# A change to a kernel

A Trainium2 kernel in raw Bass. Each change is traced through the code before it is run; then its result is given, and at the end why.

## The inputs

From the reference program:

~~~python
kernel_name = 'mk_early_fusion_d1_tok_img768_r4_f5163e'
~~~

The reference program's inputs, by name, type and shape:

~~~text
x: float32 [32, 224, 224, 3]
txt: float32 [32, 77, 192]
L0_tok_W: float32 [768, 192]
L0_tok_b: float32 [192]
L0_tok_class_token: float32 [192]
L0_tok_pos_emb: float32 [197, 192]
L0_attn_f_in: float32 [768, 192]
L0_attn_f_cw: float32 [4, 384]
L0_attn_f_cb: float32 [384]
L0_attn_f_xp: float32 [44, 384]
L0_attn_f_dtw: float32 [384, 12]
L0_attn_f_dtb: float32 [384]
L0_attn_f_Alog: float32 [384, 16]
L0_attn_f_D: float32 [384]
L0_attn_f_out: float32 [192, 384]
L0_attn_b_in: float32 [768, 192]
L0_attn_b_cw: float32 [4, 384]
L0_attn_b_cb: float32 [384]
L0_attn_b_xp: float32 [44, 384]
L0_attn_b_dtw: float32 [384, 12]
L0_attn_b_dtb: float32 [384]
L0_attn_b_Alog: float32 [384, 16]
L0_attn_b_D: float32 [384]
L0_attn_b_out: float32 [192, 384]
L0_attn_ln_g: float32 [192]
L0_attn_ln_b: float32 [192]
L0_ffn_gumbel_weights: float32 [3]
L0_ffn_n1l_g: float32 [192]
L0_ffn_n1l_b: float32 [192]
L0_ffn_n1s_g: float32 [192]
L0_ffn_n1s_b: float32 [192]
L0_ffn_w_qkv: float32 [192, 576]
L0_ffn_w_proj: float32 [192, 192]
L0_ffn_b_proj: float32 [192]
L0_ffn_n2l_g: float32 [192]
L0_ffn_n2l_b: float32 [192]
L0_ffn_n2s_g: float32 [192]
L0_ffn_n2s_b: float32 [192]
L0_ffn_w_fc1: float32 [192, 768]
L0_ffn_b_fc1: float32 [768]
L0_ffn_w_fc2: float32 [768, 192]
L0_ffn_b_fc2: float32 [192]
~~~

## The kernel

This version passes the check below. Parts that the changes do not touch are left out, as marked.

~~~python
from contextlib import ExitStack
import concourse.bass as bass
from concourse import mybir
F32 = mybir.dt.float32
BF16 = mybir.dt.bfloat16
ALU = mybir.AluOpType
ACT = mybir.ActivationFunctionType
AX_X = mybir.AxisListType.X
BATCH = 32
LARGE = BATCH // 2
PATCHES = 196
PD = 768
KP = PD // 128
TXT = 77
T = 1 + PATCHES + TXT
C = 192
CH = C // 2
INNER = 384
IC = INNER // 128
N = 16
EDD = 128 // N
TILES = 8
COLS = 128 // EDD
# ... lines 24 to 27 left out
UNITS = 2 * IC
SCANS = 2 * UNITS
HEADS = 12
HD = C // HEADS
GROUPS = HEADS // 4
QS = (0, 91, 182)
QT = 92
HID = 4 * C
HC = HID // 128
EPS = 1e-5
GAPS = 18
# ... lines 39 to 41 left out
FEAT_W = P_POS + 1 + PATCHES
I_CB, I_D, I_A = TAPS, TAPS + 1, TAPS + 2
INNER_W = I_A + N
def ago(b, m):
    return (b[0], b[1] - m)
def parity(b):
    return b[1] % 2
# ... lines 49 to 54 left out
def at(b, per_batch, n):
    return b[0] * (2 * per_batch) + (b[1] * per_batch + n)
# ... lines 57 to 70 left out
def wait(eng, sem, value):
    if isinstance(value, int) and value <= 0:
        return
    eng.wait_ge(sem, value)
def build(nc, patches, txt, tok_w, feat, w_in, inner, x_proj, dt_w, w_out, w_qk, w_v, w_proj,
          fc1, fc1_b, fc2, gumbel, rows, out):
    with ExitStack() as ctx:
        def sb(name, shape, dt=F32):
            return ctx.enter_context(nc.sbuf_tensor(name, shape, dt))
# ... lines 80 to 82 left out
        feat_s = sb("feat_s", [CH, 2, FEAT_W])
# ... lines 84 to 99 left out
        centre_w = sb("centre_w", [CH, 2, CH])
        v_mask = sb("v_mask", [QT, 3])
        sum_pick = sb("sum_pick", [128, 128])
# ... lines 103 to 112 left out
        xn = [sb(f"xn{i}", [CH, 2, T]) for i in range(2)]
        h2 = [sb(f"h2_{i}", [CH, 2, T]) for i in range(2)]
        res = sb("res", [CH, 2, T])
        cen = sb("cen", [CH, 2, T])
        rstd_a = sb("rstd_a", [CH, T])
        rstd_f = sb("rstd_f", [CH, T])
# ... lines 119 to 127 left out
        yg = sb("yg", [128, UNITS, T])
        qk_0 = sb("qk_0", [128, 2, T])
        v_s = sb("v_s", [QT, 3, HEADS * 2 * HD])
        hid = sb("hid", [128, 3 * HC, T])
        prob_t = hid[0:QT, 0:12, :].rearrange("p (r k) t -> p r k t", r=4)
        qk = [qk_0, hid[:, 12:14, :], hid[:, 14:16, :]]
        neg_max = sb("neg_max", [QT, 2, 3, 128])
        ident_4 = sb("ident_4", [QT, QT])
# ... lines 136 to 142 stand in the diff
        def a_spread(u):
            return yg[:, u, 128:256]
        y_ps = ctx.enter_context(nc.psum_tensor("y_ps", [128, 512], F32))
        b_ps = ctx.enter_context(nc.psum_tensor("b_ps", [128, 512], F32))
        a_ps = ctx.enter_context(nc.psum_tensor("a_ps", [128, 512], F32))
        f_ps = ctx.enter_context(nc.psum_tensor("f_ps", [128, 5, 512], F32))
        dt_rows = nc.dram_tensor("dt_rows", (2, IC, 128, T), F32, kind="Internal").ap()
        dtu_rows = nc.dram_tensor("dtu_rows", (2, IC, 128, T), F32, kind="Internal").ap()
# ... lines 151 to 201 left out
        r_ready = sem("r_ready")
        f_cen = sem("f_cen")
        f_sq = sem("f_sq")
        f_var = sem("f_var")
        f_ln = sem("f_ln")
        f_rstd = sem("f_rstd")
        f_y = sem("f_y")
        f_aff = sem("f_affine")
        h2_tmp = sem("h2_tmp")
        h2_ready = sem("h2_ready")
# ... lines 212 to 222 left out
        av_copied = sem("av_copied")
        osum_mm = sem("o_sums_mm")
        osum_ln = sem("o_sums_ln")
        o_inv = sem("o_sums_inverted")
        o_norm = sem("o_normed")
# ... lines 228 to 233 left out
        mlp_added = sem("mlp_added")
        fin_step = sem("fin_step")
        out_ready = sem("out_ready")
        out_stored = sem("out_stored")
# ... lines 238 to 243 left out
        PARTS = [(0, 3), (3, 6), (6, TILES)]
        CONV_GAPS = ((3, 5, 7), (4, 5, 7))
        XP_GAP = 10
# ... lines 247 to 278 stand in the diff
        def program(step, gaps_loop, front, finish):
            front()
            step((0, 0), None, None, (0, 1))
# ... lines 282 to 294 left out
        def _(sp):
            def load_patches(b):
                wait(sp, a_var, at(b, 1, 0))
# ... lines 298 to 304 stand in the diff
                sp.dma_start(out[number(b)], h2[parity(b)][:, :, :]).then_inc(out_stored, 16)
            def write_rows(b, d, u):
                before = anew(ago(b, 1), SCANS, 6 * d + 2 * u + 2, 40 * b[1] + 30 + 3 * d + u)
                sp.wait_ge(dt_ready, at(b, 6, 3 * d + u + 1))
                wait(sp, exp_done, before)
                sp.dma_start(dt_rows[d, u], dt[:, u, :]).then_inc(dt_stored[u], 16)
                sp.wait_ge(dtu_ready, at(b, 6, 3 * d + u + 1))
                wait(sp, dbu_done, before)
                sp.dma_start(dtu_rows[d, u], dtu[:, u, :]).then_inc(dtu_stored[u], 16)
            def read_half(b, q):
                d, u = q // 6, (q // 2) % IC
                sp.wait_ge(dt_stored[u], at(b, 32, 16 * (d + 1)))
                wait(sp, scan_done, anew(b, SCANS, q - 2, 40 * b[1] + 2 * q + 1))
                sp.dma_start(decay[q % 3][:, :, :], half_unit(dt_rows, q)).then_inc(dt_in[q % 3], 16)
                sp.wait_ge(dtu_stored[u], at(b, 32, 16 * (d + 1)))
                wait(sp, ysum, anew(b, SCANS, q - 3, 40 * b[1] + 2 * q + 2))
                sp.dma_start(hs[q % 4][:, :, :], half_unit(dtu_rows, q)).then_inc(dtu_in[q % 4], 16)
# ... lines 322 to 327 left out
            def front():
                load_patches((0, 0))
                load_txt((0, 0))
                sp.wait_ge(s_cp, 1)
                for dst, src in LOADS:
                    sp.dma_start(dst[tuple(slice(None) for _ in dst.shape)], src).then_inc(s_w, 16)
                first_rows((0, 0))
            def step(b, f, e, a):
                if a is not None:
                    load_patches(a)
# ... lines 338 to 348 stand in the diff
                read_half(b, 7)
                write_rows(b, 1, 2)
                for q in range(8, SCANS):
                    read_half(b, q)
                if a is not None:
                    first_rows(a)
            def finish(f, e):
                store(e[0])
                store(f[0])
                sp.wait_ge(out_stored, at(f[0], 16, 16))
# ... lines 359 to 369 left out
        def _(pe):
            def mean_mm(bank, x, done):
                for i in range(2):
                    mm = pe.matmul(bank[0:CH, 0:T], mean_w[:, :], x[:, i, :], start=(i == 0), stop=(i == 1))
                mm.then_inc(done, 1)
            def sum_states(b, q):
                wait(pe, hc_done, at(b, SCANS, q + 1))
                if q % 2 == 0:
                    wait(pe, gated, at(b, UNITS, q // 2))
                    pe.matmul(y_ps[:, 0:T], d_diag[:, q // 2, :], xc[q // 6][:, (q // 2) % IC, :],
                              start=True, stop=False, skip_group_check=True)
                for v in range(2):
                    for g in range(4):
                        mm = pe.matmul(y_ps[32 * g:32 * g + 32, 0:T], y_pick[:, 2 * (q % 2) + v, :],
# ... lines 384 to 386 left out
            def tok(b, halves):
# ... lines 388 to 390 left out
                for i in halves:
                    for k in range(KP):
                        mm = pe.matmul(a_ps[0:CH, i * PATCHES:(i + 1) * PATCHES],
# ... lines 394 to 405 left out
            def in_proj(b, d, lo, hi):
# ... lines 407 to 409 left out
                for j in range(lo, hi):
                    if j >= 1:
                        pe.wait_ge(xz_copied, at(b, 12, 6 * d + j))
                    for i in range(2):
                        mm = pe.matmul(a_ps[:, 0:T], w_in_s[:, i, d, j * 128:(j + 1) * 128],
                                       xn[parity(b)][:, i, :], start=(i == 0), stop=(i == 1))
                    mm.then_inc(xz_mm, 1)
            def x_proj_mm(b, d):
# ... lines 418 to 421 left out
                for k in range(IC):
                    mm = pe.matmul(a_ps[0:32 + 2 * N, 0:T], x_proj_s[:, d, k, :], xc[d][:, k, :],
                                   start=(k == 0), stop=(k == IC - 1))
                mm.then_inc(xp_mm, 1)
# ... lines 426 to 438 left out
            def b_spread(b, d):
                pe.wait_ge(dtlo_ready, at(b, 2, d + 1))
                wait(pe, dbu_done, at(b, SCANS, 6 * d))
                pe.matmul(b_ps[:, 0:T], spread[32:32 + 2 * N, 0, :], dt_lo[32:32 + 2 * N, :],
                          start=True, stop=True).then_inc(b_mm, 1)
            def out_proj(b, units):
                pe.wait_ge(gated, at(b, UNITS, units[-1] + 1))
                for i in range(2):
                    for u in units:
                        mm = pe.matmul(f_ps[0:CH, 3 + i, 0:T], w_out_s[:, u // IC, u % IC, i * CH:(i + 1) * CH],
# ... lines 449 to 459 stand in the diff
                pe.wait_ge(f_sq, at(f, 3, j + 1))
                mean_mm(f_ps[:, 2, :], sq_f, f_var)
            def qk_mm_one(f, g, s, bank):
# ... lines 463 to 466 left out
                else:
                    pe.wait_ge(qk_copied, at(f, 2 * GROUPS, 2 * g + s))
                for i in range(2):
                    mm = pe.matmul(f_ps[:, bank, 0:T], w_qk_s[:, i, s, g * 128:(g + 1) * 128], cen[:, i, :],
                                   start=(i == 0), stop=(i == 1))
                mm.then_inc(qk_mm, 1)
            def q_with_maxima(f, g):
                pe.wait_ge(nmx_done, at(f, STEPS, 3 * g + 3))
                if g == 0:
                    pe.wait_ge(qk_copied, at(f, 2 * GROUPS, 2 * GROUPS))
                if g == 1:
                    pe.wait_ge(mx_copied, at(f, GROUPS, 1))
                if g == 2:
                    pe.wait_ge(o_norm, at(f, GROUPS, 1))
# ... lines 481 to 484 left out
                for i in range(2):
                    mm = pe.matmul(f_ps[:, 4, 0:T], w_qk_s[:, i, 0, g * 128:(g + 1) * 128], cen[:, i, :],
                                   start=False, stop=(i == 1), skip_group_check=True)
                mm.then_inc(mx_mm, 1)
            def v_mms(f, t):
                if t > 0:
                    pe.wait_ge(v_copied, at(f, 3, t))
                for i in range(2):
                    mm = pe.matmul(f_ps[0:QT, 4, 0:C], cen[:, i, QS[t]:QS[t] + QT], w_v_s[:, i, 0:C],
                                   start=(i == 0), stop=(i == 1))
                mm.then_inc(v_mm, 1)
# ... lines 496 to 499 left out
            def scores(f, g, t):
                pe.wait_ge(qk_copied, at(f, 2 * GROUPS, 2 * g + 2))
# ... lines 502 to 506 left out
            def turned_scores(f, g, t):
                pe.wait_ge(mx_copied, at(f, GROUPS, g + 1))
                after_slot(f, SLOTS.index(("t", g, t)))
                for r in range(4):
                    rows = slice(32 * r, 32 * r + 32)
                    pe.matmul(f_ps[0:QT, r, 0:T], qk[g][rows, 1, QS[t]:QS[t] + QT], qk[g][rows, 0, :],
                              start=True, stop=True).then_inc(tr_mm, 1)
            def av(f, g):
# ... lines 515 to 532 stand in the diff
                    for g in range(GROUPS):
                        mm = pe.matmul(f_ps[0:CH, i, 0:T], w_proj_s[:, g, i * CH:(i + 1) * CH], o_s[:, g, :],
                                       start=(g == 0), stop=(g == GROUPS - 1))
                if small:
                    pe.matmul(f_ps[0:CH, 2, 0:T], w_proj_s[:, 0, 0:CH], o_s[:, 0, :], start=True, stop=False)
                    pe.matmul(f_ps[0:CH, 2, 0:T], w_proj_s[0:64, 1, 0:CH], o_s[0:64, 1, :],
                              start=False, stop=True)
                    mm = pe.matmul(f_ps[0:CH, 3, 0:T], w_proj_s[:, 0, 0:CH], o_s[:, 0, :], start=True, stop=True)
                mm.then_inc(pr_mm, 1)
            def fc1_mms(f, small, group):
                for n, (step, c) in enumerate(FC1_STEPS[small]):
# ... lines 544 to 549 left out
                    for rows, i in FC1_ROWS[small][step]:
                        mm = pe.matmul(f_ps[:, c, 0:T], fc1_s[rows, i, ch * 128:(ch + 1) * 128], cen[rows, i, :],
                                       start=((rows, i) == FC1_ROWS[small][0][0]), stop=(small or i == 1),
                                       skip_group_check=small)
# ... lines 554 to 560 stand in the diff
                        mm = pe.matmul(f_ps[0:CH, VARIANTS[v][2][i], 0:T], fc2_s[:, ch, i * CH:(i + 1) * CH],
                                       hid[:, HC * v + ch, :], start=(ch == 0), stop=(ch == HC - 1))
# ... lines 563 to 575 stand in the diff
                if gap == QK0_GAP:
                    qk_mm_one(f, 0, 0, 0)
                    qk_mm_one(f, 0, 1, 1)
                if gap in Q_GAPS:
# ... lines 580 to 594 stand in the diff
                        scores(f, g, t)
                    else:
                        turned_scores(f, g, t)
                if gap == V_GAPS[2]:
                    v_mms(f, 2)
                if gap in Q_GAPS:
# ... lines 601 to 616 stand in the diff
                    if gap < 2 * IC:
                        in_proj(x, xd, gap, gap + 1)
                if d == 0 and a is not None and gap == 6:
                    tok(a, (0,))
            def fronts_early(b, d, a, gap):
                x, xd = (b, 1) if d == 0 else (a, 0)
                if x is not None and gap == XP_GAP:
# ... lines 624 to 637 left out
            def step(b, f, e, a):
                for d in range(2):
                    for gap in range(GAPS):
                        for part in endings(d, gap, f, e):
# ... lines 642 to 644 left out
                        if gap % 3 == 1:
                            if q >= 0:
                                sum_states(b, q)
                            elif not first(b):
# ... lines 649 to 658 stand in the diff
                pe.wait_ge(s_cp, 5)
                pe.wait_ge(s_c, CONSTS)
                b = (0, 0)
                for u in range(UNITS):
                    pe.wait_ge(s_l, u + 1)
                    mm = pe.matmul(f_ps[:, 0, COLS * u:COLS * (u + 1)], a_spread(u), col_mask,
                                   start=True, stop=True)
                mm.then_inc(s_lm, 1)
# ... lines 667 to 670 left out
                x_proj_mm(b, 0)
                for j in range(IC):
                    dt_mm(b, 0, j)
# ... lines 674 to 681 stand in the diff
                        sum_states(f[0], SCANS - 1)
                    fine_early(*f, gap)
                    fine_late(*f, gap)
            program(step, pe.Fori, front, finish)
        @block.scalar
        def _(act):
            def exps(b, q, lo, hi):
                d, u, half = q // 6, (q // 2) % IC, q % 2
                dec = decay[q % 3]
                if lo == 0:
                    act.wait_ge(dt_in[q % 3], at(b, 64, 16 * (q // 3) + 16))
                    t = 0 if d == 0 else T - 1
                    act.activation(dec[:, :, t:t + 1], zero_c[:, 0:1].unsqueeze(1).broadcast_to([128, TILES, 1]),
                                   ACT.Copy).then_inc(edge, 1)
                for k in range(lo, hi):
                    t = slice(1, T) if d == 0 else slice(0, T - 1)
                    e = act.activation(dec[:, k, t], dec[:, k, t], ACT.Exp,
                                       scale=a_cols[:, d * IC + u, TILES * half + k:TILES * half + k + 1])
                if hi == TILES:
                    e.then_inc(exp_done, 1)
            def squares(x, out, ready, value, done):
                act.wait_ge(ready, value)
                act.activation(out, x, ACT.Square).then_inc(done, 1)
            def rstd(bank, out, ready, value, ln_sem, ln_value, done):
                act.wait_ge(ready, value)
                act.activation(out[:, :], bank, ACT.Ln, bias=eps_c[0:CH, 0:1]).then_inc(ln_sem, 1)
                act.wait_ge(ln_sem, ln_value)
                act.activation(out[:, :], out[:, :], ACT.Exp, scale=-0.5).then_inc(done, 1)
            def xz_copy(b, d, lo, hi):
                for j in range(lo, hi):
                    act.wait_ge(xz_mm, at(b, 12, 6 * d + j + 1))
                    if j == 0:
                        wait(act, conv_tap, at(b, 24, 12 * d))
# ... lines 715 to 743 left out
            def rstd_twice(f):
                act.wait_ge(f_var, at(f, 3, 2))
                act.activation(rstd_f[:, :], f_ps[0:CH, 2, 0:T], ACT.Ln, bias=eps_c[0:CH, 0:1]).then_inc(f_ln, 1)
# ... lines 747 to 749 left out
                act.activation(rstd_f[:, :], rstd_f[:, :], ACT.Exp, scale=-0.5).then_inc(f_rstd, 1)
                act.wait_ge(f_ln, at(f, 4, 3))
                act.activation(rstd_n, rstd_n, ACT.Exp, scale=-0.5).then_inc(f_rstd, 1)
            def q_copy(f, g, bank):
                act.wait_ge(qk_mm, at(f, 2 * GROUPS, 2 * g + 1))
                wait(act, tr_mm, at(f, 4 * STEPS, 0))
                act.activation(qk[g][:, 0, :], f_ps[:, bank, 0:T], ACT.Copy, scale=-HD ** -0.5).then_inc(qk_copied, 1)
            def k_copy(f, g, bank):
                act.wait_ge(qk_mm, at(f, 2 * GROUPS, 2 * g + 2))
                act.activation(qk[g][:, 1, :], f_ps[:, bank, 0:T], ACT.Identity, bias=k_one[:, 0:1])\
                    .then_inc(qk_copied, 1)
            def maxima_copy(f, g):
                act.wait_ge(mx_mm, at(f, GROUPS, g + 1))
                act.wait_ge(sc_mm, at(f, 4 * STEPS, 12 * g + 12))
                act.activation(qk[g][:, 0, :], f_ps[:, 4, 0:T], ACT.Copy, scale=HD ** -0.5).then_inc(mx_copied, 1)
            def v_copy(f, t):
                act.wait_ge(v_mm, at(f, 3, t + 1))
                if t == 0:
                    wait(act, av_mm, at(f, GROUPS, 0))
                act.activation(v_s[:, t, :].rearrange("p (h c) -> p h c", c=2 * HD)[:, :, 0:HD],
                               f_ps[0:QT, 4, 0:C].rearrange("p (h c) -> p h c", c=HD), ACT.Copy,
                               scale=v_mask[:, t:t + 1]).then_inc(v_copied, 1)
            def softmax_exp(f, g, t):
                act.wait_ge(tr_mm, at(f, 4 * STEPS, 4 * (3 * g + t) + 4))
                if t == 0:
                    wait(act, av_mm, at(f, GROUPS, g))
                act.activation(prob_t[:, :, t, :], f_ps[0:QT, 0:4, 0:T], ACT.Exp).then_inc(pexp, 1)
            def av_copy(f, g):
# ... lines 778 to 789 stand in the diff
                    ch = 3 * group + c
                    act.activation(hid[:, HC * (2 - step if small else 0) + ch, :], f_ps[:, c, 0:T], ACT.Identity,
                                   bias=fc1_b_s[:, ch:ch + 1]).then_inc(fc1_copied, 1)
            def gelus(f, small):
                act.wait_ge(fc1_copied, mlp_at(f, small, 3 * HC if small else HC))
                for v in range(3 if small else 1):
# ... lines 796 to 801 stand in the diff
                    if j == 1:
                        rstd_twice(f)
                    else:
                        rstd(f_ps[0:CH, 2, 0:T], rstd_f, f_var, at(f, 3, j + 1), f_ln, at(f, 4, 2 * j if j else 1), f_rstd)
                if gap == V_GAPS[1]:
# ... lines 807 to 836 stand in the diff
                    gelus(f, small)
            def fronts(b, d, a, gap):
                x, xd = (b, 1) if d == 0 else (a, 0)
                if x is not None:
# ... lines 841 to 846 left out
                    if gap in DT_GAPS:
                        dt_parts(x, xd, DT_GAPS.index(gap))
                    if gap == C_GAP:
                        c_copy(x, xd)
                if d == 0 and a is not None and gap == 9:
                    rstd(a_ps[0:CH, 0:T], rstd_a, a_var, at(a, 1, 1), a_ln, at(a, 1, 1), a_rstd)
            def fronts_late(b, d, a, gap):
                if d == 0 and a is not None and gap == 8:
                    squares(xn[parity(a)][:, :, :], sq_a, a_cen, at(a, 1, 1), a_sq)
# ... lines 856 to 861 stand in the diff
                            exps(b, q, lo, hi)
                        elif a is not None:
                            exps(a, 0, lo, hi)
                        for part in endings(d, gap, f, e):
# ... lines 866 to 868 left out
                        for part in endings(d, gap, f, e):
                            fine_late(*part)
            def front():
# ... lines 872 to 875 left out
                act.activation(inner_s[:, :, :, I_A:I_A + N], inner_s[:, :, :, I_A:I_A + N], ACT.Exp).then_inc(s_ca, 1)
                b = (0, 0)
                squares(xn[0][:, :, :], sq_a, a_cen, 1, a_sq)
# ... lines 879 to 883 left out
                    dt_parts(b, 0, j)
                c_copy(b, 0)
# ... lines 886 to 895 stand in the diff
        @block.vector
        def _(dve):
            def input_product(b, q):
# ... lines 899 to 901 left out
                dve.tensor_tensor(x[:, :, :], x[:, :, :], b_ps[:, 0:T].unsqueeze(1).broadcast_to([128, TILES, T]),
                                  ALU.mult).then_inc(dbu_done, 1)
            def scan(b, q):
# ... lines 905 to 911 left out
                dve.tensor_tensor_scan(i, a, i, 0.0, ALU.mult, ALU.add).then_inc(scan_done, 1)
            def output_product(b, q):
# ... lines 914 to 916 left out
                dve.tensor_tensor(x[:, :, :], x[:, :, :], c_s[d][:, :].unsqueeze(1).broadcast_to([128, TILES, T]),
                                  ALU.mult).then_inc(hc_done, 1)
            def gate_unit(b, u):
                d, j = u // IC, u % IC
                dve.wait_ge(ysum, at(b, SCANS, 2 * u + 2))
                if u == 0:
                    wait(dve, out_mm, at(b, 1, 0))
                dve.tensor_tensor(yg[:, u, :], y_ps[:, 0:T], zs[d][:, j, :], ALU.mult).then_inc(gated, 1)
            def centre(x, out, bank, ready, value, done):
                dve.wait_ge(ready, value)
                dve.tensor_tensor(out[:, :, :], x[:, :, :], bank.unsqueeze(1).broadcast_to([CH, 2, T]),
                                  ALU.subtract).then_inc(done, 1)
            def scale_by(out, x, r, ready, value, done):
                dve.wait_ge(ready, value)
                dve.tensor_tensor(out[:, :, :], x, r[:, :].unsqueeze(1).broadcast_to([CH, 2, T]),
                                  ALU.mult).then_inc(done, 1)
            def affine(f, j, small):
                g = (P_N1LG, P_N1SG, P_N2LG, P_N2SG)[2 * j + small]
                dve.wait_ge(f_y, at(f, 4, 3 + j))
# ... lines 936 to 946 left out
            def conv(b, d, js):
                for k in range(TAPS):
                    for j in js:
# ... lines 950 to 952 left out
                        if k == 0:
                            dve.wait_ge(xz_copied, at(b, 12, 6 * d + j + 1))
                            dve.tensor_scalar(xc[d][:, j, :], xi[:, j, t:t + T], w, inner_s[:, d, j, I_CB:I_CB + 1],
                                              ALU.mult, ALU.add).then_inc(conv_tap, 1)
                        else:
                            dve.wait_ge(conv_tap, at(b, 24, 12 * d + before + 1))
                            dve.scalar_tensor_tensor(out=xc[d][:, j, :], in0=xi[:, j, t:t + T], scalar=w,
                                                     in1=xc[d][:, j, :], op0=ALU.mult, op1=ALU.add)\
                                .then_inc(conv_tap, 1)
            def dt_sum(b, d, j):
                dve.wait_ge(sp_ln, at(b, 6, 3 * d + j + 1))
                dve.wait_ge(dtv_relu, at(b, 6, 3 * d + j + 1))
                dve.tensor_tensor(dt[:, j, :], dt[:, j, :], dtu[:, j, :], ALU.add).then_inc(dt_ready, 1)
                dve.wait_ge(dt_ready, at(b, 6, 3 * d + j + 1))
                dve.wait_ge(silu_done, at(b, 4, 2 * d + 2))
# ... lines 968 to 986 stand in the diff
                wait(dve, mx_mm, at(f, GROUPS, 1 if g == 2 else 0))
                dve.tensor_reduce(neg_max[:, g % 2, t, :].rearrange("p (r c) -> p r c", r=4)[:, :, HD],
# ... lines 989 to 995 stand in the diff
            def add_biased(bank, i, p, added):
                dve.scalar_tensor_tensor(out=res[:, i, :], in0=f_ps[0:CH, bank, 0:T], scalar=feat_s[:, i, p:p + 1],
                                         in1=res[:, i, :], op0=ALU.add, op1=ALU.add).then_inc(added, 1)
            def add_bias_sum(i, j, added):
                dve.tensor_scalar(res[:, i, :], res[:, i, :], bias_sum[:, i, j:j + 1], None, ALU.add)\
# ... lines 1001 to 1016 left out
            def add_mlp(f, small):
                dve.wait_ge(fc2_mm, variant_at(f, small, 1))
                if small:
                    add_gated(slice(0, 2), slice(0, 2), 0, mlp_added, 2)
                else:
                    for i in range(2):
                        add_biased(i, i, P_BFC2, mlp_added)
            def last_sum(f, small):
                start = uneven(f, small, 0, 4, 0)
# ... lines 1026 to 1066 stand in the diff
                if x is not None:
                    if gap in CONV_GAPS[d]:
                        conv(x, xd, (CONV_GAPS[d].index(gap),))
                    if gap - 1 in DT_GAPS:
                        dt_sum(x, xd, DT_GAPS.index(gap - 1))
                if d == 0 and a is not None:
                    if gap == 7:
                        tok_add(a)
                    if gap == 8:
                        centre(h[parity(a)], xn[parity(a)], a_ps[0:CH, 0:T], a_mean, at(a, 1, 1), a_cen)
                    if gap == 10:
                        scale_by(xn[parity(a)], xn[parity(a)][:, :, :], rstd_a, a_rstd, at(a, 1, 1), xn_ready)
            def step(b, f, e, a):
# ... lines 1080 to 1085 stand in the diff
                            elif not first(b):
                                output_product(ago(b, 1), SCANS - 1)
                        if gap % 3 == 1:
# ... lines 1089 to 1102 left out
            def front():
                dve.memset(mean_w[:, :], 1.0 / C).then_inc(s_c, 1)
# ... lines 1105 to 1110 left out
                for i in range(2):
                    for c in range(2):
                        dve.tensor_tensor(h[c][:, i, 0:1], feat_s[:, i, P_CLS:P_CLS + 1],
                                          feat_s[:, i, P_POS:P_POS + 1], ALU.add).then_inc(s_c, 1)
                    dve.tensor_scalar(feat_s[:, i, P_POS + 1:FEAT_W], feat_s[:, i, P_POS + 1:FEAT_W],
                                      feat_s[:, i, P_TOKB:P_TOKB + 1], None, ALU.add).then_inc(s_c, 1)
                dve.memset(gate[2 * C // 6:CH, 2:3], 0.0).then_inc(s_c, 1)
                dve.wait_ge(s_c, 13)
                dve.tensor_reduce(gate_sum[:, 0:1], gate[:, 0:3], AX_X, ALU.add).then_inc(s_c, 1)
# ... lines 1120 to 1164 left out
                dve.tensor_copy(sum_pick[:, :].rearrange("p (r c) -> p r c", r=4),
                                ident[:, :].rearrange("p (r c) -> p r c", r=4)[:, :, HD:HD + 1]
                                .broadcast_to([128, 4, 2 * HD])).then_inc(s_c, 1)
                for t in range(3):
                    dve.tensor_copy(v_s[:, t, :].rearrange("p (h c) -> p h c", c=2 * HD)[:, :, HD:2 * HD],
                                    v_mask[:, t:t + 1].unsqueeze(1).broadcast_to([QT, HEADS, HD])).then_inc(s_c, 1)
                dve.tensor_tensor(centre_w[:, 0, :], ident[0:CH, 0:CH], mean_w[:, :], ALU.subtract).then_inc(s_c, 1)
                dve.tensor_scalar(centre_w[:, 1, :], mean_w[:, :], -1.0, None, ALU.mult).then_inc(s_c, 1)
                for i in range(2):
                    for j, p in enumerate((P_BPROJ, P_BFC2)):
                        dve.tensor_tensor(bias_sum[:, i, j:j + 1], feat_s[:, i, p:p + 1], gate_sum[:, i:i + 1],
                                          ALU.mult).then_inc(s_c, 1)
# ... lines 1177 to 1179 left out
                for u in range(UNITS):
                    dve.tensor_tensor(a_spread(u).rearrange("p (n e) -> p n e", n=N),
                                      inner_s[:, u // IC, u % IC, I_A:I_A + N].unsqueeze(2).broadcast_to([128, N, EDD]),
                                      dd_mask.unsqueeze(1).broadcast_to([128, N, EDD]), ALU.mult).then_inc(s_l, 1)
                tok_add(b)
                centre(h[0], xn[0], a_ps[0:CH, 0:T], a_mean, 1, a_cen)
                dve.wait_ge(s_lm, 1)
                dve.tensor_scalar(a_cols[:, :, :], f_ps[:, 0, 0:UNITS * COLS].rearrange("p (u c) -> p u c", c=COLS),
                                  -1.0, None, ALU.mult).then_inc(s_ac, 1)
                scale_by(xn[0], xn[0][:, :, :], rstd_a, a_rstd, 1, xn_ready)
                conv(b, 0, (0, 1, 2))
                for j in range(IC):
# ... lines 1192 to 1204 stand in the diff
    import numpy as np
    import concourse.bacc as bacc
    from concourse.bass_utils import run_bass_kernel_spmd as run
# ... lines 1208 to 1255 left out
    rows = nc.dram_tensor("bc_rows", (2, 2 * N, T), F32, kind="Internal").ap()
# ... lines 1257 to 1260 left out
~~~

## The check

Each version is built for the chip and then run in the instruction-level simulator with its race detector on. The run must end, and the outputs must be finite and agree with the reference within bounds. A version can fail by a data race, a semaphore race, a deadlock, NaN or inf, wrong values, a read of memory that it has not written, or a refusal by the build. The simulator fills memory that was never written with NaN and refuses most reads of bytes that still belong to an earlier tile. The race detector takes semaphore waits and drains, with what follows from them, as order. Queue order serves between TensorE's matmuls and transposes, except in the row-tile case below; on another engine it does not order a compute instruction's write after an earlier compute instruction's read, whatever the distance. It also counts as data races, when nothing orders them, two engines on one PSUM bank and 32-partition quadrant, reads included; two matmuls from different row tiles of one tiling mode into one bank and quadrant; and two Pool instructions in which different Q7 cores both read or both write the same 16 partitions, the cores being counted from each operand's start partition. A wait on an engine's compute instruction covers its earlier compute instructions. Most reads of SBUF or PSUM bytes last written under another tensor's name are refused, padding included.

## Change 1, to the kernel above

~~~diff
--- before.py
+++ after.py
@@ -136,7 +136,7 @@
         k_one = sb("k_one", [128, 1])
         o_s = sb("o_s", [128, GROUPS, T])
         sq_a = xp[0:CH, 0:3, :].rearrange("p a t -> p (a t)")[:, 0:2 * T].rearrange("p (a t) -> p a t", a=2)
-        sq_f = hid[0:CH, 0:2, :]
+        sq_f = sb("sq_f", [CH, 2, T])[:, :, :]
         rstd_n = hid[0:CH, 16, :]
         pick_dd, dd_mask, col_mask = yg[:, 0, 0:8], yg[:, 0, 8:16], yg[:, 0, 16:32]
         turned_w = hid[:, 0:6, :].rearrange("p a t -> p (a t)")
@@ -247,32 +247,37 @@
         DT_GAPS = (11, 12, 13)
         C_GAP = 14
         B_GAP = 15
-        CENTRE_GAPS = (5, 7, 32)
-        VAR_GAPS = (6, 8, 33)
-        QK0_GAP = 9
-        V_GAPS = (9, 10, 10)
-        Q_GAPS = (11, 12)
+        RESIDUAL_GAP = 4
+        CENTRE_GAPS = (5, 8, 35)
+        VAR_GAPS = (6, 9, 36)
+        SCALE_GAPS = (7, 10, 37)
+        CENTRE_BANKS = (3, 3, 0)
+        QK0_GAP = 11
+        V_GAPS = (11, 12, 12)
+        Q_GAPS = (13, 14)
         STEPS = 3 * GROUPS
         SLOTS = [("s", 0, 0), ("s", 0, 1), ("s", 0, 2), ("s", 1, 0), ("t", 0, 0), ("s", 1, 1), ("t", 0, 1),
                  ("s", 1, 2), ("t", 0, 2), ("s", 2, 0), ("t", 1, 0), ("s", 2, 1), ("t", 1, 1), ("s", 2, 2),
                  ("t", 1, 2), ("t", 2, 0), ("t", 2, 1), ("t", 2, 2)]
-        SLOT_GAP = 10
-        MAX_GAPS = (13, 18, 24)
-        AV_GAPS = (19, 25, 28)
-        SUM_GAPS = (20, 26, 28)
-        NORM_GAPS = (21, 27, 29)
-        PROJ_GAP = 30
-        FC1_GAPS = (34, 35)
-        GELU_GAP = 36
-        FC2_GAPS = (37, 38)
-        VARIANTS = [(CH, 2, (0, 1)), (CH, 1, (2,)), (C // 3, 1, (0,))]
+        SLOT_GAP = 12
+        MAX_GAPS = (15, 20, 26)
+        AV_GAPS = (21, 27, 30)
+        SUM_GAPS = (22, 28, 31)
+        NORM_GAPS = (24, 30, 33)
+        AV_BANKS, SUM_BANKS = (4, 4, 0), (4, 4, 1)
+        PROJ_GAP = 33
+        FC1_GAPS = (38, 39)
+        GELU_GAP = 40
+        FC2_GAPS = (41, 42)
+        LAST = 45 - 2 * GAPS
+        VARIANTS = [(CH, 2, (0, 1)), (CH, 1, (0,)), (C // 3, 1, (1,))]
         FC1_ROWS = {False: [[(slice(0, CH), 0), (slice(0, CH), 1)]],
                     True: [[(slice(0, C // 3), 0)], [(slice(C // 3, CH), 0)], [(slice(0, CH), 1)]]}
         FC1_STEPS = {small: [(step, c) for step in range(len(FC1_ROWS[small])) for c in range(3)]
                      for small in (False, True)}
         block = ctx.enter_context(nc.Block())
         def endings(d, gap, f, e):
-            if d == 0 and gap <= 4 and e is not None:
+            if d == 0 and gap <= LAST and e is not None:
                 yield (*e, 2 * GAPS + gap)
             if f is not None:
                 yield (*f, d * GAPS + gap)
@@ -298,7 +303,7 @@
                 wait(sp, tok_mm, at(b, 1, 0))
                 sp.dma_start(xp[:, :, :], patches[number(b)]).then_inc(s_x, 16)
             def load_txt(b):
-                wait(sp, h2_ready, at(ago(b, 1), 1, 0))
+                wait(sp, h2_tmp, at(ago(b, 1), 2, 0))
                 sp.dma_start(h[parity(b)][:, :, 1 + PATCHES:T], txt[number(b)]).then_inc(s_txt[parity(b)], 16)
             def store(b):
                 sp.wait_ge(out_ready, at(b, 1, 1))
@@ -338,11 +343,11 @@
                 read_half(b, 2)
                 read_half(b, 3)
                 read_half(b, 4)
-                if e is not None:
-                    store(e[0])
                 if a is not None:
                     load_txt(a)
                 read_half(b, 5)
+                if e is not None:
+                    store(e[0])
                 write_rows(b, 1, 0)
                 read_half(b, 6)
                 write_rows(b, 1, 1)
@@ -449,11 +454,11 @@
                                        yg[:, u, :], start=(u == 0), stop=(u == UNITS - 1))
                 if units[-1] == UNITS - 1:
                     mm.then_inc(out_mm, 1)
-            def f_centre_mm(x, ready, value):
+            def f_centre_mm(bank, x, ready, value):
                 pe.wait_ge(ready, value)
                 for o in range(2):
                     for i in range(2):
-                        mm = pe.matmul(f_ps[0:CH, o, 0:T], centre_w[:, int(i != o), :], x[:, i, :],
+                        mm = pe.matmul(f_ps[0:CH, bank + o, 0:T], centre_w[:, int(i != o), :], x[:, i, :],
                                        start=(i == 0), stop=(i == 1))
                 mm.then_inc(f_cen, 1)
             def f_var_mm(f, j):
@@ -515,18 +520,17 @@
                 pe.wait_ge(pexp, at(f, STEPS, 3 * g + 3))
                 if g < GROUPS - 1:
                     pe.wait_ge(mx_copied, at(f, GROUPS, g + 2))
-                else:
-                    pe.wait_ge(o_norm, at(f, GROUPS, g))
                 for k in range(3):
                     for r in range(4):
                         hd = 4 * g + r
-                        mm = pe.matmul(f_ps[32 * r:32 * r + 32, 4, 0:T], v_s[:, k, hd * 2 * HD:(hd + 1) * 2 * HD],
+                        mm = pe.matmul(f_ps[32 * r:32 * r + 32, AV_BANKS[g], 0:T], v_s[:, k, hd * 2 * HD:(hd + 1) * 2 * HD],
                                        prob_t[:, r, k, :], start=(k == 0), stop=(k == 2),
                                        skip_group_check=True)
                 mm.then_inc(av_mm, 1)
             def spread_sums(f, g):
                 pe.wait_ge(av_copied, at(f, GROUPS, g + 1))
-                pe.matmul(f_ps[:, 4, 0:T], sum_pick[:, :], o_s[:, g, :], start=True, stop=True).then_inc(osum_mm, 1)
+                pe.matmul(f_ps[:, SUM_BANKS[g], 0:T], sum_pick[:, :], o_s[:, g, :], start=True, stop=True)\
+                    .then_inc(osum_mm, 1)
             def proj(f, small):
                 pe.wait_ge(o_norm, at(f, GROUPS, GROUPS))
                 for i in range(2):
@@ -554,7 +558,7 @@
                     mm.then_inc(fc1_mm, 1)
             def fc2_mms(f, small, v, halves):
                 pe.wait_ge(gelu_done, variant_at(f, small, v + 1))
-                if v == 2:
+                if v > 0:
                     pe.wait_ge(mlp_added, at(f, 2, 2))
                 for i in halves:
                     for ch in range(HC):
@@ -563,13 +567,12 @@
                 if halves[-1] == VARIANTS[v][1] - 1:
                     mm.then_inc(fc2_mm, 1)
             def fine_early(f, small, gap):
-                if gap == 40 and small:
-                    fc2_mms(f, small, 2, (0,))
-                if gap == 3:
-                    out_proj(f, (UNITS - 1,))
+                if gap == FC2_GAPS[1] + 2 and small:
+                    fc2_mms(f, small, 1, (0,))
                 if gap in CENTRE_GAPS:
                     j = CENTRE_GAPS.index(gap)
-                    f_centre_mm(*[(res, r_ready, at(f, 1, 1)), (h2[parity(f)], h2_ready, at(f, 1, 1)),
+                    f_centre_mm(CENTRE_BANKS[j],
+                                *[(cen, r_ready, at(f, 1, 1)), (h2[parity(f)], h2_ready, at(f, 1, 1)),
                                   (res, x3_step, uneven(f, small, 2, 5, 5 if small else 2))][j])
                 if gap in VAR_GAPS:
                     f_var_mm(f, VAR_GAPS.index(gap))
@@ -580,15 +583,11 @@
                     qk_mm_one(f, Q_GAPS.index(gap) + 1, 0, 4)
                 if gap == V_GAPS[1]:
                     v_mms(f, 1)
-                if gap in AV_GAPS:
-                    av(f, AV_GAPS.index(gap))
-                if gap in SUM_GAPS[:2]:
-                    spread_sums(f, SUM_GAPS.index(gap))
-                if gap == PROJ_GAP:
-                    proj(f, small)
             def fine_late(f, small, gap):
                 if gap == V_GAPS[0]:
                     v_mms(f, 0)
+                if gap in AV_GAPS:
+                    av(f, AV_GAPS.index(gap))
                 if 0 <= gap - SLOT_GAP < len(SLOTS):
                     kind, g, t = SLOTS[gap - SLOT_GAP]
                     if kind == "s":
@@ -601,16 +600,20 @@
                     qk_mm_one(f, Q_GAPS.index(gap) + 1, 1, 4)
                 if gap in MAX_GAPS:
                     q_with_maxima(f, MAX_GAPS.index(gap))
-                if gap == SUM_GAPS[2]:
-                    spread_sums(f, 2)
+                if gap in SUM_GAPS:
+                    spread_sums(f, SUM_GAPS.index(gap))
+                if gap == PROJ_GAP:
+                    proj(f, small)
                 if gap in FC1_GAPS:
                     fc1_mms(f, small, FC1_GAPS.index(gap))
-                if gap == FC2_GAPS[0] and not small:
-                    fc2_mms(f, small, 0, (0,))
-                if gap == FC2_GAPS[1]:
-                    fc2_mms(f, small, 0, (0, 1) if small else (1,))
-                if gap == FC2_GAPS[1] + 1 and small:
-                    fc2_mms(f, small, 1, (0,))
+                if gap in FC2_GAPS:
+                    fc2_mms(f, small, 0, (FC2_GAPS.index(gap),))
+                if gap == FC2_GAPS[1] + 2 and small:
+                    fc2_mms(f, small, 2, (0,))
+                if gap == 1:
+                    out_proj(f, (3, 4))
+                if gap == 3:
+                    out_proj(f, (UNITS - 1,))
             def fronts(b, d, a, gap):
                 x, xd = (b, 1) if d == 0 else (a, 0)
                 if x is not None:
@@ -649,10 +652,8 @@
                                 sum_states(ago(b, 1), SCANS - 1)
                         for part in endings(d, gap, f, e):
                             fine_late(*part)
-                        if (d, gap) == (1, GAPS - 4):
-                            out_proj(b, range(UNITS - 2))
-                        if (d, gap) == (1, GAPS - 3):
-                            out_proj(b, (UNITS - 2,))
+                        if (d, gap) == (1, GAPS - 1):
+                            out_proj(b, (0, 1, 2))
                         fronts(b, d, a, gap)
             def front():
                 pe.wait_ge(s_w, 16 * len(LOADS))
@@ -674,8 +675,8 @@
                 c_spread(b, 0)
                 b_spread(b, 0)
             def finish(f, e):
-                for gap in range(2 * GAPS + 5):
-                    if gap <= 4:
+                for gap in range(2 * GAPS + LAST + 1):
+                    if gap <= LAST:
                         fine_early(*e, 2 * GAPS + gap)
                         fine_late(*e, 2 * GAPS + gap)
                     if gap == 1:
@@ -778,12 +779,13 @@
                 act.wait_ge(av_mm, at(f, GROUPS, g + 1))
                 if g == 0:
                     wait(act, pr_mm, at(f, 1, 0))
-                act.activation(o_s[:, g, :], f_ps[:, 4, 0:T], ACT.Copy).then_inc(av_copied, 1)
+                act.activation(o_s[:, g, :], f_ps[:, AV_BANKS[g], 0:T], ACT.Copy).then_inc(av_copied, 1)
             def invert_sums(f, g):
                 act.wait_ge(osum_mm, at(f, GROUPS, g + 1))
-                act.activation(f_ps[:, 4, 0:T], f_ps[:, 4, 0:T], ACT.Ln).then_inc(osum_ln, 1)
+                sums = f_ps[:, SUM_BANKS[g], 0:T]
+                act.activation(sums, sums, ACT.Ln).then_inc(osum_ln, 1)
                 act.wait_ge(osum_ln, at(f, GROUPS, g + 1))
-                act.activation(f_ps[:, 4, 0:T], f_ps[:, 4, 0:T], ACT.Exp, scale=-1.0).then_inc(o_inv, 1)
+                act.activation(sums, sums, ACT.Exp, scale=-1.0).then_inc(o_inv, 1)
             def fc1_copy(f, small, group):
                 for n, (step, c) in enumerate(FC1_STEPS[small]):
                     act.wait_ge(fc1_mm, mlp_at(f, small, len(FC1_STEPS[small]) * group + n + 1))
@@ -796,6 +798,17 @@
                     part = hid[:, HC * v:HC * (v + 1), :]
                     act.activation(part, part, ACT.Gelu).then_inc(gelu_done, 1)
                 act.preload_act_table_set("natural_log_exp_and_others")
+            def fine_first(f, gap):
+                if 0 <= gap - 1 - SLOT_GAP < len(SLOTS):
+                    kind, g, t = SLOTS[gap - 1 - SLOT_GAP]
+                    if kind == "t":
+                        softmax_exp(f, g, t)
+                if gap - 1 in MAX_GAPS:
+                    maxima_copy(f, MAX_GAPS.index(gap - 1))
+                if gap - 1 in AV_GAPS:
+                    av_copy(f, AV_GAPS.index(gap - 1))
+                if gap - 1 in SUM_GAPS:
+                    invert_sums(f, SUM_GAPS.index(gap - 1))
             def fine_mid(f, small, gap):
                 if gap in VAR_GAPS:
                     j = VAR_GAPS.index(gap)
@@ -807,30 +820,19 @@
                     v_copy(f, 1)
                 if gap in Q_GAPS:
                     q_copy(f, Q_GAPS.index(gap) + 1, 4)
-                if gap in AV_GAPS:
-                    av_copy(f, AV_GAPS.index(gap))
-                if gap in SUM_GAPS[:2]:
-                    invert_sums(f, SUM_GAPS.index(gap))
             def fine_late(f, small, gap):
                 if gap in CENTRE_GAPS:
                     j = CENTRE_GAPS.index(gap)
-                    squares(f_ps[0:CH, 0:2, 0:T], sq_f, f_cen, at(f, 3, j + 1), f_sq)
+                    bank = CENTRE_BANKS[j]
+                    squares(f_ps[0:CH, bank:bank + 2, 0:T], sq_f, f_cen, at(f, 3, j + 1), f_sq)
                 if gap == QK0_GAP:
                     q_copy(f, 0, 0)
                     k_copy(f, 0, 1)
                     v_copy(f, 0)
-                if 0 <= gap - SLOT_GAP < len(SLOTS):
-                    kind, g, t = SLOTS[gap - SLOT_GAP]
-                    if kind == "t":
-                        softmax_exp(f, g, t)
                 if gap == V_GAPS[2]:
                     v_copy(f, 2)
                 if gap in Q_GAPS:
                     k_copy(f, Q_GAPS.index(gap) + 1, 4)
-                if gap in MAX_GAPS:
-                    maxima_copy(f, MAX_GAPS.index(gap))
-                if gap == SUM_GAPS[2]:
-                    invert_sums(f, 2)
                 if gap in FC1_GAPS:
                     fc1_copy(f, small, FC1_GAPS.index(gap))
                 if gap == GELU_GAP:
@@ -856,6 +858,8 @@
             def step(b, f, e, a):
                 for d in range(2):
                     for gap in range(GAPS):
+                        for ending in endings(d, gap, f, e):
+                            fine_first(ending[0], ending[2])
                         q = d * 6 + gap // 3 + 1
                         lo, hi = PARTS[gap % 3]
                         if q < SCANS:
@@ -886,10 +890,12 @@
                 act.wait_ge(s_ac, 1)
                 exps(b, 0, 0, TILES)
             def finish(f, e):
-                for gap in range(2 * GAPS + 5):
-                    if gap <= 4:
+                for gap in range(2 * GAPS + LAST + 1):
+                    if gap <= LAST:
+                        fine_first(e[0], 2 * GAPS + gap)
                         fine_mid(*e, 2 * GAPS + gap)
                         fine_late(*e, 2 * GAPS + gap)
+                    fine_first(f[0], gap)
                     fine_mid(*f, gap)
                     fine_late(*f, gap)
             program(step, act.Fori, front, finish)
@@ -968,19 +974,19 @@
                 dve.tensor_tensor(dtu[:, j, :], dt[:, j, :], xc[d][:, j, :], ALU.mult).then_inc(dtu_ready, 1)
             def residual(f):
                 dve.wait_ge(out_mm, at(f, 1, 1))
-                wait(dve, out_ready, at(f, 1, 0))
-                dve.tensor_tensor(res[:, :, :], f_ps[0:CH, 3:5, 0:T], xn[parity(f)][:, :, :], ALU.add)\
+                dve.tensor_tensor(cen[:, :, :], f_ps[0:CH, 3:5, 0:T], xn[parity(f)][:, :, :], ALU.add)\
                     .then_inc(r_ready, 1)
+                wait(dve, out_stored, at(ago(f, 1), 16, 0))
+                for i in range(2):
+                    dve.tensor_scalar(h2[parity(f)][:, i, :], h[parity(f)][:, i, :], feat_s[:, i, P_LNB:P_LNB + 1],
+                                      None, ALU.add).then_inc(h2_tmp, 1)
             def add_mixer(f):
                 dve.wait_ge(f_y, at(f, 4, 1))
-                wait(dve, out_stored, at(ago(f, 1), 16, 0))
-                for i in range(2):
-                    dve.scalar_tensor_tensor(out=h2[parity(f)][:, i, :], in0=cen[:, i, :],
-                                             scalar=feat_s[:, i, P_LNG:P_LNG + 1], in1=h[parity(f)][:, i, :],
-                                             op0=ALU.mult, op1=ALU.add).then_inc(h2_tmp, 1)
                 dve.wait_ge(h2_tmp, at(f, 2, 2))
                 for i in range(2):
-                    a = dve.tensor_scalar(h2[parity(f)][:, i, :], h2[parity(f)][:, i, :], feat_s[:, i, P_LNB:P_LNB + 1], None, ALU.add)
+                    a = dve.scalar_tensor_tensor(out=h2[parity(f)][:, i, :], in0=cen[:, i, :],
+                                                 scalar=feat_s[:, i, P_LNG:P_LNG + 1], in1=h2[parity(f)][:, i, :],
+                                                 op0=ALU.mult, op1=ALU.add)
                 a.then_inc(h2_ready, 1)
             def row_maxima(f, g, t):
                 dve.wait_ge(sc_mm, at(f, 4 * STEPS, 4 * (3 * g + t) + 4))
@@ -989,7 +995,7 @@
                                   f_ps[0:QT, 0:4, 0:T], AX_X, ALU.min).then_inc(nmx_done, 1)
             def divide_sums(f, g):
                 dve.wait_ge(o_inv, at(f, GROUPS, g + 1))
-                dve.tensor_tensor(o_s[:, g, :], o_s[:, g, :], f_ps[:, 4, 0:T], ALU.mult).then_inc(o_norm, 1)
+                dve.tensor_tensor(o_s[:, g, :], o_s[:, g, :], f_ps[:, SUM_BANKS[g], 0:T], ALU.mult).then_inc(o_norm, 1)
             def add_gated(banks, halves, g, added, by=1):
                 dve.scalar_tensor_tensor(out=res[:, halves, :], in0=f_ps[0:CH, banks, 0:T], scalar=gate[:, g:g + 1],
                                          in1=res[:, halves, :], op0=ALU.mult, op1=ALU.add).then_inc(added, by)
@@ -1026,41 +1032,43 @@
                 dve.wait_ge(mlp_added, at(f, 2, 2))
                 if small:
                     dve.wait_ge(fc2_mm, variant_at(f, True, 2))
-                    add_gated(2, 0, 1, fin_step)
+                    add_gated(0, 0, 1, fin_step)
                     dve.wait_ge(fc2_mm, variant_at(f, True, 3))
                     dve.wait_ge(fin_step, start + 1)
-                    add_gated(0, 0, 2, fin_step)
+                    add_gated(1, 0, 2, fin_step)
                     add_bias_sum(1, 1, fin_step)
                     dve.wait_ge(fin_step, start + 3)
                     add_bias_sum(0, 1, fin_step)
                     dve.wait_ge(fin_step, start + 4)
                 x = h2[parity(f)][:, :, :]
                 dve.tensor_tensor(x, x, res[:, :, :], ALU.add).then_inc(out_ready, 1)
+            def fine_first(f, gap):
+                if 0 <= gap - 1 - SLOT_GAP < len(SLOTS):
+                    kind, g, t = SLOTS[gap - 1 - SLOT_GAP]
+                    if kind == "s":
+                        row_maxima(f, g, t)
+                if gap in NORM_GAPS:
+                    divide_sums(f, NORM_GAPS.index(gap))
             def fine(f, small, gap):
-                if gap == 4:
+                if gap == RESIDUAL_GAP:
                     residual(f)
-                if gap in VAR_GAPS:
-                    j = VAR_GAPS.index(gap)
+                if gap in SCALE_GAPS:
+                    j = SCALE_GAPS.index(gap)
+                    centred = f_ps[0:CH, CENTRE_BANKS[j]:CENTRE_BANKS[j] + 2, 0:T]
                     if j == 1:
-                        scale_by(res, f_ps[0:CH, 0:2, 0:T], rstd_f, f_rstd, at(f, 4, 2), f_y)
-                        scale_by(cen, f_ps[0:CH, 0:2, 0:T], rstd_n, f_rstd, at(f, 4, 3), f_y)
+                        scale_by(res, centred, rstd_f, f_rstd, at(f, 4, 2), f_y)
+                        scale_by(cen, centred, rstd_n, f_rstd, at(f, 4, 3), f_y)
                     else:
-                        scale_by(cen, f_ps[0:CH, 0:2, 0:T], rstd_f, f_rstd, at(f, 4, 2 * j if j else 1), f_y)
+                        scale_by(cen, centred, rstd_f, f_rstd, at(f, 4, 2 * j if j else 1), f_y)
                     if j == 0:
                         add_mixer(f)
                     else:
                         affine(f, j - 1, small)
-                if 0 <= gap - SLOT_GAP < len(SLOTS):
-                    kind, g, t = SLOTS[gap - SLOT_GAP]
-                    if kind == "s":
-                        row_maxima(f, g, t)
-                if gap in NORM_GAPS:
-                    divide_sums(f, NORM_GAPS.index(gap))
                 if gap == PROJ_GAP + 1:
                     add_attention(f, small)
-                if gap == 39:
+                if gap == FC2_GAPS[1] + 1:
                     add_mlp(f, small)
-                if gap == 40:
+                if gap == 2 * GAPS + LAST:
                     last_sum(f, small)
             def fronts(b, d, a, gap):
                 x, xd = (b, 1) if d == 0 else (a, 0)
@@ -1080,6 +1088,8 @@
                 for d in range(2):
                     for gap in range(GAPS):
                         q = d * 6 + gap // 3
+                        for ending in endings(d, gap, f, e):
+                            fine_first(ending[0], ending[2])
                         if gap % 3 == 0:
                             if q > 0:
                                 output_product(b, q - 1)
@@ -1192,13 +1202,15 @@
                     dt_sum(b, 0, j)
                 input_product(b, 0)
             def finish(f, e):
-                for gap in range(2 * GAPS + 5):
+                for gap in range(2 * GAPS + LAST + 1):
                     if gap == 0:
                         output_product(f[0], SCANS - 1)
                     if gap == 2:
                         gate_unit(f[0], UNITS - 1)
-                    if gap <= 4:
+                    if gap <= LAST:
+                        fine_first(e[0], 2 * GAPS + gap)
                         fine(*e, 2 * GAPS + gap)
+                    fine_first(f[0], gap)
                     fine(*f, gap)
             program(step, dve.Fori, front, finish)
 def kernel(**inputs):
~~~

### Trace

1. Hunks in order.
- `sq_f` moves from `hid[0:CH, 0:2, :]` to its own tensor, 2·274·4 = 2192 bytes per partition.
- Gap constants move. `LAST = 45 - 36 = 9`, so the ending `e` runs to gap 9 of the next step. New: `RESIDUAL_GAP`, `SCALE_GAPS`, `CENTRE_BANKS`, `AV_BANKS`, `SUM_BANKS`. Small variants 1 and 2 use `f_ps` banks 0 and 1.
- SP: `load_txt` waits `h2_tmp`, and `store` moves after `read_half(b, 5)`.
- PE: `f_centre_mm` takes a bank, and its first call reads `cen`. `av` and `spread_sums` take banks, and the `o_norm` wait in `av` goes. `v > 0` waits `mlp_added`. `out_proj` is split into (0,1,2), (3,4), (5,).
- ACT: `fine_first` runs softmax exps, maxima copies, AV copies and inversions one gap later.
- DVE: `residual` writes `cen`, loses `wait(dve, out_ready, at(f, 1, 0))`, and writes h + bias into `h2`. `add_mixer` adds the product. `scale_by` moves to `SCALE_GAPS`. `last_sum` runs at gap 45. `fine_first` runs maxima and divisions.
- All three `finish` loops run to `LAST`.

2. `sq_f`. ACT writes it in `squares` before PE reads it in `f_var_mm` behind `f_sq`. The write for j=1 follows `rstd`'s wait on `f_var` for j=0, so the earlier PE read is covered. The space total cannot be formed from the printed lines, and the growth is small.

3. `out_proj` accumulation. Units 0–2 start banks 3 and 4 after gap 35 of the older batch. Could `add_attention` still read bank 3? The centre matmul at gap 35 early waits `x3_step`, which DVE raises after that read. Bank 4 was last read by the division for g=1, and `proj` waits for all `o_norm`. Units 3,4 (gap 1) and unit 5 (gap 3) continue the sum. The older batch meanwhile uses banks 2 (gap 36) and 0–2 (gaps 38, 39), so no start flag clears banks 3 and 4. This closes.

4. `cen`. `residual` at gap 4 overwrites the older batch's MLP input. Its last PE readers are `fc1_mms` at 39, which is gap 3 late. `endings` yields `e` before `f`, so `out_proj(f, (UNITS - 1,))` follows, and its `out_mm` is what `residual` awaits. A wait on the matmul covers earlier ones. The later rewrite at gap 7 waits `f_rstd`, which follows the centre matmul's reads through `f_cen`, `f_sq` and `f_var`.

5. Overlap of banks. The newer batch centres in banks 3 and 4 at gaps 5 and 8; the older has fc2 in banks 0 and 1 at gaps 5, 6 and 8. Bank 2 is written at gap 6 after the `fc2_mms` wait on `gelu_done`, which covers ACT's fc1 copies. Small variant 1 at gap 8 rewrites bank 0 behind `mlp_added`. `QK0_GAP` 11 needs banks 0 and 1 free; its first wait is left out, and no verdict rests on it.

6. Attention. g=0: the last scores slot is gap 14, maxima 15, first turned slot 16. g=1: 19, 20, 22. g=2: 25, 26, 27. `av` runs at 21, 27 and 30, after last turned slots 20, 26 and 29. For g=2, bank 0 is free: `pexp` covers the ACT read of banks 0–3. `spread_sums` at 31 uses bank 1. For g=1, bank 4 is guarded by `o_norm` in `q_with_maxima` and by `mx_copied` in `av`. `proj` at 33 waits `o_norm` 3, raised in DVE `fine_first` at 33 from an inversion at ACT gap 32. No cycle appears.

7. `h2` and `h`. `residual` waits `out_stored` before writing `h2`. `h` is now read only by the instructions that raise `h2_tmp`, so `load_txt`'s new wait matches. In `add_mixer`, `h2_tmp` reaches 2 before the in-place add. This closes.

8. `res`. The removed wait tied the new batch's first write of `res` to the older batch's last read, made by `last_sum`: `dve.tensor_tensor(x, x, res[:, :, :], ALU.add).then_inc(out_ready, 1)`. The first write now is `scale_by(res, centred, rstd_f, f_rstd, at(f, 4, 2), f_y)` at gap 10. Does something else order them? Take `finish` on DVE, where no scans stand between:
- gap 9: `fine(*e, 45)` issues `last_sum`, reading `res`; `fine_first(f, 9)` and `fine(f, 9)` match nothing.
- gap 10: `e` has ended; `fine_first(f, 10)` matches nothing; `fine(f, 10)` waits `f_rstd` and writes `res`.

Only the `f_rstd` wait lies between.

9. That chain, followed backwards: `f_rstd` value 2 comes from ACT `rstd_twice` at gap 9, which waits `f_var`. PE raises `f_var` at gap 9 after `f_sq`; ACT squares at gap 8 after `f_cen`; PE centres at gap 8 after `h2_ready`, raised by DVE at gap 7. PE's other recent wait is `mlp_added`, also gap 7. All these DVE sources precede `last_sum`. It waits at most for `fc2_mm` and `fin_step`, which order things before its own read, not after it. Lines 747–749 of `rstd_twice` are left out; every printed wait in the chain leads back to gap 7.

10. Does the DVE queue order the pair? By the check's rule, queue order outside TensorE does not order a compute instruction's write after an earlier compute instruction's read, whatever the distance. The Trainium skill's Vector page says a held instruction starts only when earlier ones finish, but also warns that the drain is a start-to-start gap, not a visibility fence; outside TensorE, between an engine's compute instructions, the detector takes only waits and drains, with what follows from them, as order. SP waits `out_ready` to store, but nothing on DVE waits for that store before gap 10. In the main loop, left-out scan lines might add a DVE self-wait between the two; in `finish` the whole loop is printed and has none.

11. Weighing. Banks, accumulation and slot order close, and no deadlock or missing write was found. The leading fault is the unordered overwrite of `res` after `last_sum` reads it, following the dropped `out_ready` wait. It is present in `finish` on every schedule, and possibly earlier in the loop. The forecast is a data race reported on `res`.

Verdict before the run: it fails with a data race (chance of passing: 14 in 100).

### Result

The version failed with a data race.

~~~text
RaceCondition: Single-core race (core 0)
WRITE(res) without proper synchronization with prior op READ(res) which is DVE instruction #308, but this WRITE is only synchronized with DVE instructions through #306.
Prior Instruction I-12606 : DVE TensorTensor wait:S[mlp_added]>=2 out=[dt.float32@h2_0_set:[[548, 96], [1, 548]]] in=[dt.float32@h2_0_set:[[548, 96], [1, 548]], dt.float32@res_set:[[548, 96], [1, 548]]] op=AluOpType.add  update:S[out_ready]++1
Current Instruction I-12612 : DVE TensorTensor wait:S[f_rstd]>=6 out=[dt.float32@res_set:[[548, 96], [1, 548]]] in=[dt.float32@f_ps_set+1536:[[2560, 96], [512, 2], [1, 274]], dt.float32@rstd_f_set:[[274, 96], [0, 2], [1, 274]]] op=AluOpType.mult  update:S[f_y]++1
~~~

## Trying a fix

Step 8 found this. I-12606 is `last_sum` of batch (0, 0), DVE #308, reading `res`; I-12612 is `scale_by(res, ...)` of batch (0, 1), where `at(f, 4, 2)` is 6. Its `f_rstd` order reaches only #306. The overwrite needs the dropped `out_ready` wait, now beside itself.

~~~diff
--- before.py
+++ after.py
@@ -1057,4 +1057,5 @@
                     centred = f_ps[0:CH, CENTRE_BANKS[j]:CENTRE_BANKS[j] + 2, 0:T]
                     if j == 1:
+                        wait(dve, out_ready, at(f, 1, 0))
                         scale_by(res, centred, rstd_f, f_rstd, at(f, 4, 2), f_y)
                         scale_by(cen, centred, rstd_n, f_rstd, at(f, 4, 3), f_y)
~~~

For batch (0, 1) the new wait asks `out_ready` for 1, the increment of the very instruction that reads `res`. That `last_sum` stands at gap 9, the wait at gap 10, so DVE cannot block itself, and the first batch skips or passes it at 0. Later uses of `res` follow this write. No space or count changes. The other moved accesses trace to waits; a second fault behind left-out lines remains possible. Chance of passing: 84 in 100.

The patched version passed the check.

The pass confirms the forecast and shows that a wait in front of `scale_by(res, ...)` is enough for the check; the patched version was not run on a chip. The patch cures the fault: it restores the dropped order between `last_sum` and the next write of `res`, at the instruction that now makes that write. Putting the wait back in `residual` would not do: gap 4 comes before the gap 9 increment on the same DVE program, so DVE would block itself.

## Why change 1 failed

The deciding rule is the check's: outside TensorE, queue order does not order a compute instruction's write after an earlier compute instruction's read, whatever the distance. Before the change, `residual` made the next batch's first write of `res`, behind its own `out_ready` wait.

On a chip, harm is unlikely. The Trainium skill calls VectorE strict FIFO and shows the next operation issuing after the last input is consumed. Its measured hazards are reads after writes, so this is an inference, not run.

The trace in hindsight. The forecast was right. Steps 8 to 10 decided it: the dropped wait, the chain back to gap 7, and the queue-order rule. Step 7 is false in "`h` is now read only by the instructions that raise `h2_tmp`": `centre(h[parity(a)], xn[parity(a)], ...)` also reads it. The message bears on step 10's doubt about the loop: its two wait values belong to the first two batches, so the reported pair is likely in a step, with no sufficient wait in its left-out lines. Step 9 is false in saying that `last_sum` waits at most for `fc2_mm` and `fin_step`: it first waits `mlp_added`; that wait too only orders things before its read. Step 9 left lines 747–749 unseen and step 5 the first wait at `QK0_GAP`; the message and the patched version's pass contradict neither.

To carry over. When a change moves the write that reuses a buffer to another instruction and drops the wait before the old write, trace the waits and drains before the new write back to see whether any of them is ordered after the last read. Under this check that is needed even when both are compute instructions on one queue, unless the engine is TensorE.
